# A change to a kernel

A Trainium2 kernel in Tile. Each change is traced through the code before it is run; then its result is given, and at the end why.

## The inputs

From the reference program:

~~~python
kernel_name = 'mk_gps_d1_gnn_r8_59c911'
~~~

The reference program's inputs, by name, type and shape:

~~~text
x: float32 [1250, 768]
src: int32 [21250]
dst: int32 [21250]
L0_gnn_norm_g: float32 [768]
L0_gnn_norm_b: float32 [768]
L0_gnn_W1: float32 [768, 768]
L0_gnn_a_src1: float32 [4, 192]
L0_gnn_a_dst1: float32 [4, 192]
L0_gnn_b1: float32 [768]
L0_gnn_W2: float32 [768, 192]
L0_gnn_a_src2: float32 [2, 96]
L0_gnn_a_dst2: float32 [2, 96]
L0_gnn_b2: float32 [192]
L0_gnn_Wu: float32 [960, 768]
L0_gnn_bu: float32 [768]
L0_mix_kqv_w: float32 [2304, 768]
L0_mix_kqv_b: float32 [2304]
L0_mix_proj_w: float32 [768, 768]
L0_mix_proj_b: float32 [768]
L0_mix_w: float32 [12, 32, 64]
L0_ffn_router_w: float32 [8, 768]
L0_ffn_w1: float32 [8, 256, 768]
L0_ffn_w2: float32 [8, 768, 256]
~~~

## The kernel

This version passes the check below. Parts that the changes do not touch are left out, as marked.

~~~python
from contextlib import ExitStack
import concourse.bass as bass
import concourse.tile as tile
from concourse import mybir
from concourse.masks import make_identity
from concourse._compat import with_exitstack
from concourse.bass_types import dram_disjoint_views
F32 = mybir.dt.float32
BF16 = mybir.dt.bfloat16
I32 = mybir.dt.int32
I16 = mybir.dt.int16
AF = mybir.ActivationFunctionType
ALU = mybir.AluOpType
AX = mybir.AxisListType
PSUM = bass.MemoryType.PSUM
N = 1250
D = 768
P = 125
NT = N // P
# ... lines 20 to 23 left out
NE, FI = 8, 256
NQ = NE + (2 * (P * NT // 2 - P) + P * NT + NE * (P - 1)) // P
DX = D + 2
NQ1 = (2 * N + NE * P // 2) // P
# ... lines 28 to 33 left out
NCH = NEDGE // P
# ... lines 35 to 39 left out
HW = HALF + 1
# ... lines 41 to 46 left out
GW = 198
HC = 196
CH = C1 // 2
# ... lines 50 to 59 left out
):
# ... lines 61 to 99 left out
    resp = ctx.enter_context(tc.tile_pool(name="resp", bufs=1))
    acc = resp.tile([P, NT, H1 * GW], F32, name="acc")
# ... lines 102 to 115 left out
    def transposed(psum, in_tile, cols, emit, tag, rows=P, bufs=None):
        for b0 in range(0, len(cols), 4):
            n = min(4, len(cols) - b0)
            pt = psum.tile([128, 4, P], F32, tag="tr", name=f"tr_{tag}_{b0}", bufs=bufs)
# ... lines 120 to 199 left out
    for name in ("dst", "src"):
        e_f = edc.tile([P, NCH], F32, name=f"{name}_f")
        edges[name] = e_f
        for c0, n in ((0, 128), (128, NCH - 128)):
            e_r = wgc.tile([128, P], F32, tag="er", name=f"er_{name}_{c0}", bufs=1)
            nc.vector.tensor_copy(e_r[:n, :], e_is[name, c0][:n, :])
            pt = ps.tile([P, 128], F32, tag="tr", name=f"pt_{name}_{c0}")
# ... lines 207 to 223 left out
    nc.vector.tensor_scalar(hi, edges["dst"], float(P), None, op0=ALU.subtract)
    nc.vector.tensor_tensor(off[:, 1, : NCH - SLACK], hi[:, : NCH - SLACK], mid[:, SLACK:], ALU.is_ge)
    nc.vector.tensor_reduce(bad[:, NT : NT + 1], off.rearrange("p a c -> p (a c)"), AX.X, ALU.max)
    def with_loops(rows, t):
        own = rows[:, t * P : (t + 1) * P]
        nc.vector.tensor_tensor(own, own, identb, ALU.add)
    def masked(pool, rows, t, bufs=None):
# ... lines 231 to 237 left out
    def adjacency():
        pe, due = {}, []
        first = {t: min(c for c in range(NCH) if t in tiles_of(c)) for t in range(NT)}
        last = {t: max(c for c in range(NCH) if t in tiles_of(c)) for t in range(NT)}
# ... lines 242 to 254 left out
        def turned_counts(t, cf):
            with_loops(cf, t)
            masked(adp, cf, t, bufs=1)
            for u0 in range(0, NT, 4):
                n = min(4, NT - u0)
                pt = ps.tile([128, 4, P], F32, tag="tr", name=f"ct_{t}_{u0}")
# ... lines 261 to 264 left out
        def later(c, fn, *args):
            due.append((c, fn, args))
        def chain(t, c):
            pi = counted(t)
            def second():
                cf = parted(t, pi)
                later(c + 7, turned_counts, t, cf)
            later(c + 3, second)
        for c in range(NCH):
# ... lines 274 to 286 left out
            for i, t in enumerate(tl):
                if c == first[t]:
                    pe[t] = ps.tile([P, 512], F32, tag="pe", name=f"pe_{t}")
                nc.tensor.matmul(
                    pe[t][:, : TH + 1], oh_d[:, i * P : (i + 1) * P], oh_s, start=(c == first[t]), stop=(c == last[t])
                )
                if c == last[t]:
                    later(c + 1, chain, t, c + 1)
            yield
        while due:
            due.sort(key=lambda d: d[0])
            d = due.pop(0)
            d[1](*d[2])
    steps = adjacency()
    def adj(n=NCH):
        for _ in range(n):
            if next(steps, 0) == 0:
# ... lines 304 to 306 left out
    for h in range(H2):
        for i in range(2):
            pr = wg.tile([CH, 2 * H1, C2], F32, tag="wT", name=f"pr_{h}_{i}", bufs=3)
            nc.vector.tensor_tensor(
                pr, R[:, :, h * (C2 + 1) : h * (C2 + 1) + C2],
                a2[:, i, h * C2 : (h + 1) * C2].unsqueeze(1).to_broadcast([CH, 2 * H1, C2]), ALU.mult,
            )
            nc.vector.tensor_reduce(R[:, :, score_col[h][i] : score_col[h][i] + 1], pr, AX.X, ALU.add)
# ... lines 315 to 322 left out
    for h in range(H1):
        wT = []
        for j in range(2):
            wT.append(wg.tile([CH, D], F32, tag="wT", name=f"wT_{h}_{j}", bufs=3))
            q0 = (2 * h + j) * CH
            for b0, n in ((0, 4), (4, 2)):
                pt = ps.tile([128, 4, 128], F32, tag="tr", name=f"w1t_{h}_{j}_{b0}")
                for i in range(n):
                    nc.tensor.transpose(pt[:CH, i, :], w1_sb[:, b0 + i, q0 : q0 + CH], ident)
# ... lines 332 to 342 left out
        for i, cb in enumerate((c1b, c0b)):
            pc = ps.tile([P, GW], F32, tag="ac", name=f"pc_{h}_{i}")
            for j in range(2):
                nc.tensor.matmul(
                    pc, vv[:, 2 * h + j, i : i + 1].to_broadcast([CH, P]), R[:, 2 * h + j, :],
# ... lines 348 to 351 left out
    for q in range(2 * H1):
        nc.tensor.matmul(
            pc2, b1T[:, q : q + 1].to_broadcast([CH, P]), R[:, q, :HC], start=(q == 0), stop=(q == 2 * H1 - 1)
# ... lines 355 to 360 left out
    def normalised(g):
        t0, t1 = g * GT, (g + 1) * GT
        for t in range(t0, t1):
            stats_of(ln, acc[:, t, :D], mv1[:, t, :], f"a{t}")
        rs1 = rstd_of(ln, mv1, "a", t0, t1)
        for t in range(t0, t1):
            xn = acc[:, t, :D]
            nc.vector.tensor_scalar(
                xn, xn, mv1[:, t, 0:1], rs1[:, t - t0 : t - t0 + 1], op0=ALU.subtract, op1=ALU.mult
            )
    def by_features(g):
        for t in range(g * GT, (g + 1) * GT):
            def keep_xn(b0, n, pt, t=t):
                nc.scalar.copy(xnT[:, b0 : b0 + n, t * P : (t + 1) * P], pt[:, :n, :])
            transposed(ps, acc[:, t, :D], BLOCKS, keep_xn, f"xn{t}")
    def spread(pool, psum, v, n, dram, r0, name):
        pt = psum.tile([128, 128], F32, tag="tr", name=f"pt_{name}")
# ... lines 378 to 388 left out
    def bounds(pool, psum, s, mx, heads, row0, name):
# ... lines 390 to 393 left out
        nc.vector.tensor_tensor(ab[:, :, 0, :], s[:, :, 1, :], mt, ALU.subtract)
        nc.vector.scalar_tensor_tensor(ab[:, :, 1, :], s[:, :, 1, :], SLOPE, mt, op0=ALU.mult, op1=ALU.subtract)
        spread(pool, psum, ab.rearrange("p h a t -> p (h a t)"), heads * 2 * NT, ab_d, row0, f"ab_{name}")
    def projected(pool, w_sb, part, g, tag, pump):
        pT = pool.tile([128, KD, GN], F32, tag="pT", name=f"pT_{tag}_{g}", bufs=1)
        sT = pool.tile([128, KD, GN], F32, tag="sT", name=f"sT_{tag}_{g}", bufs=1)
        for f0 in range(0, KD, 2):
            pk = pump.psum.tile([128, 2, GN], F32, tag="pk", name=f"pk_{tag}_{g}_{f0}")
# ... lines 402 to 415 left out
    class Pump:
        def __init__(self, psum, fn=lambda: None):
            self.psum, self.fn = psum, fn
# ... lines 419 to 421 left out
    with tc.tile_pool(name="kpp", bufs=1) as kpp:
# ... lines 423 to 433 left out
        for t in range(NT):
            stats_of(ln, acc[:, t, :D], mv2[:, t, :], f"b{t}")
# ... lines 436 to 438 left out
        for g in range(NG):
            kT, k2T = projected(kt, wk_sb, 0, g, "k", Pump(ps, lambda: adj(6)))
            for tt in range(GT):
# ... lines 442 to 448 left out
                nc.scalar.activation(kp, pkp.rearrange("p f m -> p (f m)"), AF.Exp)
# ... lines 450 to 455 left out
        nc.vector.tensor_reduce(nbad, pb, AX.X, ALU.add)
# ... lines 457 to 462 left out
        for t0, n in ((0, 4), (4, 4), (8, 2)):
            pst = ps.tile([2 * H1, 4 * P], F32, tag="tr", name=f"pst_{t0}")
# ... lines 465 to 476 left out
        def score_of(cb):
            return cb.rearrange("p (h c) -> p h c", c=GW)[:, :, HC : HC + 2].unsqueeze(3).to_broadcast(four)
        def of_tokens(v):
            return v.unsqueeze(1).unsqueeze(1).to_broadcast(four)
# ... lines 481 to 489 left out
        def maxima():
            for h0 in range(0, H1, 2):
                rows1 = rwp.tile([P, 2, N], F32, tag="rows", name=f"rows1_{h0}")
                for i in range(2):
                    nc.sync.dma_start(out=rows1[:, i, :], in_=to_all(sr_d, (h0 + i) * N, [[1, N]]))
                for t in range(NT):
                    nm = rwp.tile([P, N], BF16, tag="nm", name=f"nmr_{h0}_{t}", bufs=2)
                    nc.sync.dma_start(out=nm, in_=nm_d[t])
                    for i in range(2):
                        greatest(rwp, nm, rows1[:, i, :], mx1[:, h0 + i, t : t + 1], f"{t}_{h0 + i}")
                        yield
# ... lines 501 to 508 left out
        for r in range(3):
            pt = ps.tile([128, 128], F32, tag="tr", name=f"pks_{r}")
# ... lines 511 to 513 left out
        for k in range(KD):
            pS = ps.tile([128, NF], F32, tag="ac", name=f"pS_{k}")
            for t in range(NT):
                nc.tensor.matmul(pS, acc[:, t, k * 128 : (k + 1) * 128], kps[t], start=(t == 0), stop=(t == NT - 1))
            nc.scalar.copy(sT_[:, k, :], pS)
            for _ in range(4 if k >= 2 else 0):
                next(mxs, 0)
# ... lines 521 to 537 left out
    for t in range(NT):
        tmp = gt_.tile([P, H1 * GW], F32, tag="tmp", name=f"tmp_{t}")
        nc.vector.scalar_tensor_tensor(tmp, c1b, am2[:, t : t + 1], c0b, op0=ALU.mult, op1=ALU.add)
        for hf in range(2):
# ... lines 542 to 547 left out
            nc.vector.scalar_tensor_tensor(
                acc[:, t, cs], pg, rs2[:, t : t + 1], tmp[:, cs], op0=ALU.mult, op1=ALU.add
            )
            for _ in range(2 if hf else 1):
                next(mxs, 0)
        av = acc[:, t, :].rearrange("p (h c) -> p h c", c=GW)
        nc.gpsimd.memset(av[:, :, HC : HC + 1], 1.0)
    for _ in mxs:
        pass
    order_.__exit__(None, None, None)
    closed(gtp_, w12p_)
    def projected_values(psum, pj_sb):
        for r in range(3):
            for hf in range(2):
                pm = psum.tile([128, 384], F32, tag="ac", name=f"pm_{r}_{hf}")
# ... lines 563 to 569 left out
    def query(pool, psum, g, pump):
        qT, q2T = projected(pool, wq_sb, 1, g, "q", pump)
        for r in range(3):
            gs = slice(g * GN, (g + 1) * GN)
            pq = psum.tile([128, GN], F32, tag="ac", name=f"pq_{g}_{r}")
# ... lines 575 to 578 left out
            nc.scalar.activation(qpn[:, r, gs], pq, AF.Exp)
            pd = psum.tile([128, GN], F32, tag="ac", name=f"pd_{g}_{r}")
# ... lines 581 to 583 left out
            nc.vector.reciprocal(den, den)
# ... lines 585 to 591 left out
    with tc.If(flag > 0):
        with tc.tile_pool(name="gd", bufs=1) as gd, tc.tile_pool(name="ps_g", bufs=1, space=PSUM) as ps_g:
            for own, other in (("dst", "src"), ("src", "dst")):
                up = gd.tile([P, NCH], F32, tag="up", name=f"g_up_{own}")
                nc.vector.tensor_scalar(up, edges[other], float(HALF), None, op0=ALU.is_ge)
                gmod = gd.tile([P, NCH], F32, tag="gmod", name=f"g_mod_{own}")
                nc.vector.scalar_tensor_tensor(gmod, up, -float(HALF), edges[other], op0=ALU.mult, op1=ALU.add)
                gw = gd.tile([P, NCH], F32, tag="gw", name=f"g_wgt_{own}")
                nc.vector.tensor_scalar(gw, up, float(GBASE - 1), 1.0, op0=ALU.mult, op1=ALU.add)
                for tiles in PASSES:
                    nt = len(tiles)
                    sums = gd.tile([P, 2, 2, HW], F32, tag="acc", name=f"acc_{own}_{tiles[0]}")
                    nc.gpsimd.memset(sums[:, :nt], 0.0)
                    c = 0
                    for gi, size in enumerate(GROUPS):
                        pg = [
                            ps_g.tile([P, 2, 512], F32, tag=f"pg{i}", name=f"pg_{own}_{tiles[i]}_{gi}")
                            for i in range(nt)
                        ]
                        for j in range(size):
                            gs = gd.tile([P, HW], BF16, tag="gs", name=f"gs_{own}_{tiles[0]}_{c}", bufs=2)
# ... lines 613 to 615 left out
                            gt = gd.tile([P, 2 * P], BF16, tag="gt", name=f"gt_{own}_{tiles[0]}_{c}", bufs=2)
                            nc.vector.tensor_scalar(
                                gt[:, : nt * P], iota[:, tiles[0] * P : (tiles[0] + nt) * P],
                                edges[own][:, c : c + 1], None, op0=ALU.is_equal,
# ... lines 620 to 627 left out
                        for i in range(nt):
                            pi = gd.tile([P, HW], I32, tag="gpi", name=f"gpi_{own}_{tiles[i]}_{gi}")
                            nc.scalar.copy(pi.rearrange("p (a c) -> p a c", a=2), pg[i][:, :, :HB])
                            two = gd.tile([P, 2, HW], I32, tag="two", name=f"two_{own}_{tiles[i]}_{gi}")
                            nc.vector.tensor_scalar(two[:, 0, :], pi, GBASE - 1, None, op0=ALU.bitwise_and)
                            nc.vector.tensor_scalar(two[:, 1, :], pi, 12, None, op0=ALU.logical_shift_right)
                            nc.vector.tensor_tensor(sums[:, i], sums[:, i], two, ALU.add)
                    for i, t in enumerate(tiles):
                        full = gd.tile([P, N], F32, tag="full", name=f"full_{own}_{t}")
                        nc.vector.tensor_copy(full.rearrange("p (a c) -> p a c", a=2), sums[:, i, :, :HALF])
                        with_loops(full, t)
                        if own == "src":
# ... lines 640 to 650 left out
    TH_ = NT // 2
    HN = TH_ * P
    pa_, ps_pa = opened(name="ps_pa", bufs=1, space=PSUM)
    def attend(pool, s, sx, rowt, h, u, hf, hv, cw, pas, tag):
        e1 = pool.tile([P, HN], F32, tag="e1", name=f"e1_{tag}_{h}_{hf}_{u}", bufs=2)
        nc.scalar.activation(e1, rowt[:, 0, :], AF.Exp, bias=s[:, h, 0, u : u + 1])
        e2 = pool.tile([P, HN], F32, tag="e2", name=f"e2_{tag}_{h}_{hf}_{u}", bufs=2)
        nc.scalar.activation(e2, rowt[:, 1, :], AF.Exp, bias=sx[:, h, u : u + 1])
# ... lines 659 to 665 left out
    def row_tile(pool, h0, h, hf, tag):
        rowt = pool.tile([P, 2, HN], F32, tag="rowt", name=f"rowt_{tag}_{h}_{hf}", bufs=2)
        nc.sync.dma_start(out=rowt, in_=to_all(ab_d, ((h0 + h) * 2) * N + hf * HN, [[N, 2], [1, HN]]))
# ... lines 669 to 673 left out
    def first_layer():
        for h in range(H1):
            for hf in range(2):
                rowt = row_tile(gap, 0, h, hf, "a")
                pas = [ps_pa.tile([P, 256], F32, tag=f"pa{i}", name=f"pa_a_{h}_{hf}_{i}") for i in range(TH_)]
                for u in range(NT):
                    attend(gap, s1, s1x, rowt, h, u, hf, acc[:, u, h * GW : h * GW + HC + 1], HC + 1, pas, "a")
                    yield
                for i in range(TH_):
                    t = hf * TH_ + i
                    rden = gap.tile([P, 1], F32, tag="rden", name=f"rden_a_{h}_{t}", bufs=2)
                    nc.vector.reciprocal(rden, pas[i][:, HC : HC + 1])
# ... lines 686 to 688 left out
    q1_, q1 = opened(name="q1", bufs=1)
    fl = first_layer()
    for g in range(NG):
        query(q1, ps_b, g, Pump(ps_b, lambda: [next(fl, 0) for _ in range(2)]))
    pj_sb = weight(mw, proj_wT, "pj_sb", nc.sync)
    for _ in range(8):
        next(fl, 0)
    projected_values(ps_b, pj_sb)
    wu_sb = weight(mw, Wu[0:D, :], "wu_sb", nc.sync)
    for _ in fl:
        pass
# ... lines 700 to 718 left out
    psc_, ps_c = opened(name="ps_c", bufs=1, space=PSUM)
    def updates():
        for t in range(NT):
# ... lines 722 to 724 left out
            po = ps_c.tile([P, 2, 512], F32, tag="po", name=f"po_{t}")
            ts = slice(t * P, (t + 1) * P)
            for hf in range(2):
# ... lines 728 to 732 left out
                yield
            nc.scalar.copy(acc[:, t, :D].rearrange("p (a c) -> p a c", a=2), po[:, :, :384])
            nc.gpsimd.tensor_tensor(acc[:, t, :D], acc[:, t, :D], xr, ALU.add)
# ... lines 736 to 745 left out
    with tc.manual_schedule(engines={ET.PE, ET.Activation}):
        for _ in range(9):
            next(ups, 0)
        bounds(g2m, ps_c, s2, mx2, H2, H1 * 2 * NT, "g2")
        for _ in range(3):
            next(ups, 0)
    pcs = ps_c.tile([P, NE], F32, tag="tr", name="pcs")
# ... lines 753 to 764 left out
    def second_layer(h, hf):
        rowt = row_tile(gap, H1, h, hf, "b")
        pas = [ps_pa.tile([P, 256], F32, tag=f"pa{i}", name=f"pa_b_{h}_{hf}_{i}") for i in range(TH_)]
        for u in range(NT):
            attend(gap, s2, s2x, rowt, h, u, hf, h2[:, u, h * (C2 + 1) : (h + 1) * (C2 + 1)], C2 + 1, pas, "b")
            yield
        for i in range(TH_):
# ... lines 772 to 775 left out
            nc.vector.reciprocal(rden, pas[i][:, C2 : C2 + 1])
            nc.vector.tensor_scalar(o2s[t][:, h * C2 : (h + 1) * C2], pas[i][:, :C2], rden, None, op0=ALU.mult)
    oTs = {}
    def out_turned(psum, t, bufs=None):
# ... lines 780 to 783 left out
        transposed(psum, o2s[t], [(0, C2), (C2, C2)], keep_o2, f"o2{t}", bufs=bufs)
        oTs[t] = oT
    def updated(psum, t):
        oT = oTs.pop(t)
        po = psum.tile([P, 2, 512], F32, tag="po", name=f"po2_{t}", bufs=1)
# ... lines 789 to 794 left out
        xa = acc[:, t, :D].rearrange("p (a c) -> p a c", a=2)
        nc.vector.tensor_tensor(xa, po[:, :, :384], xa, ALU.add)
        stats_of(g2p, acc[:, t, :D], mv3[:, t, :], f"c{t}")
    x2Ts = {}
    def update_turned(psum, t, bufs=None):
# ... lines 800 to 802 left out
        transposed(psum, acc[:, t, :D], BLOCKS, keep_xm, f"xm{t}", bufs=bufs)
        x2Ts[t] = xT
    def logits(pl, t):
        xT = x2Ts.pop(t)
        for k in range(KD):
            nc.tensor.matmul(pl, xT[:, k, :], rw[:, k, :], start=(k == 0), stop=(k == KD - 1))
    rs3s = {}
    def stored(hf):
        t0, t1 = hf * TH_, (hf + 1) * TH_
        rs3 = rs3s[hf] = rstd_of(small, mv3, "c", t0, t1)
        nc.vector.tensor_copy(acc[:, t0:t1, D : D + 1], mv3[:, t0:t1, 0:1])
        nc.vector.tensor_copy(acc[:, t0:t1, D + 1 : DX], rs3.unsqueeze(2))
        for t in range(t0, t1):
            nc.sync.dma_start(out=x2_t[:, t, :], in_=acc[:, t, :DX])
            if not hf:
                nc.sync.dma_start(out=xh_t[:, t, :], in_=acc[:, t, :DX])
    for h in range(H2):
        for u, _ in enumerate(second_layer(h, 0)):
            if u % 5 in (1, 3):
                next(ups, 0)
    for _ in ups:
        pass
    closed(oup_, qpp_, mw_, mop_, xnp_)
    rtc = ctx.enter_context(tc.tile_pool(name="rtc", bufs=1))
    ew1p = ctx.enter_context(tc.tile_pool(name="ew1p", bufs=1))
    ew1 = ew1p.tile([128, NE, KD, FI], F32, name="ew1")
    for e_ in range(NE):
        nc.sync.dma_start(out=ew1[:, e_], in_=w1T[e_].rearrange("(k p) i -> p k i", p=128))
    share = rtc.tile([P, NQ], F32, name="share")
    take = rtc.tile([P, 3, NQ], I32, name="take")
    whose = rtc.tile([P, NQ], I32, name="whose")
    used = rtc.tile([1, 1], I32, name="used")
# ... lines 835 to 840 left out
    places = rtc.tile([P, NQ], F32, name="places")
    nc.gpsimd.iota(places, pattern=[[1, NQ]], base=0, channel_multiplier=0, allow_small_or_imprecise_dtypes=True)
# ... lines 843 to 846 left out
    nc.vector.tensor_tensor(low_i[:, 0, :], ids_i, low_i[:, 1, :], ALU.subtract)
# ... lines 848 to 851 left out
    before = rtc.tile([P, NE, NE], F32, name="before")
    nc.gpsimd.memset(before, 0.0)
    for i in range(1, NE):
        nc.gpsimd.memset(before[:, i, 0:i], 1.0)
    lg = rtc.tile([P, NT, NE], F32, name="lg")
    rank = rtc.tile([P, NT, NE], F32, name="rank")
    sel = rtc.tile([P, NT, NE], F32, name="sel")
    pick = rtc.tile([P, NT, 2, NE], F32, name="pick")
    pos = rtc.tile([P, NT, NE], F32, name="pos")
# ... lines 861 to 872 stand in the diff
        for b in bufs:
            nc.gpsimd.memset(b[:, :pad, :], 0.0)
        nc.gpsimd.memset(bufs[0][:, pad : pad + 1, :], start)
        src_v = v if len(v.shape) > 2 else v.unsqueeze(2)
        nc.vector.tensor_copy(bufs[0][:, pad + 1 :, :], src_v[:, : n - 1, :])
        step, cur = 1, 0
        while step < n:
            a, b = bufs[cur], bufs[1 - cur]
            nc.vector.tensor_tensor(b[:, pad:, :], a[:, pad:, :], a[:, pad - step : pad + n - step, :], ALU.add)
            step, cur = 2 * step, 1 - cur
        return bufs[cur][:, pad:, :]
    def picked(i, hs, v, of):
        n = hs.stop - hs.start
        each2 = rtc.tile([P, NT, 2, NE], F32, tag="each2", name=f"each2_{i}_{hs.start}")
        nc.vector.tensor_tensor(each2[:, :n], of[:, hs], v, ALU.mult)
# ... lines 888 to 906 stand in the diff
        nc.vector.tensor_scalar(sel[:, hs], rank[:, hs], 2.0, None, op0=ALU.is_lt)
        yield
        pcum = psum.tile([P, 2, TH_, NE], F32, tag="rt" if hf else "tr", name=f"pcum_{hf}", bufs=1)
        nc.tensor.matmul(pcum[:, 0], upper, sel[:, hs], start=True, stop=True)
        nc.tensor.matmul(pcum[:, 1], ones[:P, :P], sel[:, hs], start=True, stop=True)
        for k in range(2):
# ... lines 913 to 919 stand in the diff
        if hf:
            nc.vector.tensor_tensor(cum, cum, first.unsqueeze(1).to_broadcast(three), ALU.add)
        nc.vector.tensor_tensor(loads[hf], cum[:, TH_ - 1, :], tot[:, TH_ - 1, :], ALU.add)
        nc.vector.tensor_tensor(pos[:, hs], pcum[:, 0], cum, ALU.add)
        picked(0, hs, pos[:, hs].unsqueeze(2).to_broadcast([P, TH_, 2, NE]), pick)
        over2 = rtc.tile([P, TH_ * 2, NT - 1], F32, tag="over2", name=f"over2_{hf}")
        nc.vector.tensor_tensor(
            over2, at[:, 0, hs].rearrange("p t k -> p (t k)").unsqueeze(2).to_broadcast([P, TH_ * 2, NT - 1]),
            tens[:, 1:].unsqueeze(1).to_broadcast([P, TH_ * 2, NT - 1]), ALU.is_ge,
        )
        nc.vector.tensor_reduce(nth[:, hs].rearrange("p t k -> p (t k)"), over2, AX.X, ALU.add)
        nc.vector.scalar_tensor_tensor(r_[:, hs], nth[:, hs], -float(P), at[:, 0, hs], op0=ALU.mult, op1=ALU.add)
    def rows_of(hf):
        hs = slice(hf * TH_, (hf + 1) * TH_)
        nc.vector.tensor_tensor(
            oh_r[:, hf * NT : (hf + 1) * NT, :],
            r_[:, hs].rearrange("p t k -> p (t k)").unsqueeze(2).to_broadcast([P, NT, P]),
            col.unsqueeze(1).to_broadcast([P, NT, P]), ALU.is_equal,
        )
    def first_tiles(psum):
        h0, two0 = slice(0, TH_), [P, TH_, 2, NE]
        nc.vector.tensor_scalar(first, loads[0], float(P), None, op0=ALU.max)
        m0 = rtc.tile([P, TH_, 2], F32, name="m0")
        nc.vector.tensor_scalar(m0, nth[:, h0], 1.0, None, op0=ALU.is_lt)
        pick0 = rtc.tile(two0, F32, name="pick0")
        nc.vector.tensor_tensor(pick0, pick[:, h0], m0.unsqueeze(3).to_broadcast(two0), ALU.mult)
        what0 = rtc.tile([P, TH_ * 2, 2, NE], BF16, name="what0")
        for i in range(2):
            nc.vector.tensor_tensor(
# ... lines 949 to 962 stand in the diff
            out_turned(ps_c, t)
            updated(ps_c, t)
            yield
        stored(0)
        for t in range(TH_):
            update_turned(ps_c, t)
            yield
            pl = ps_c.tile([P, NE], F32, tag="tr", name=f"plg_{t}")
            logits(pl, t)
            nc.scalar.copy(lraw[:, t, :], pl)
# ... lines 973 to 979 stand in the diff
            next(fh, 0)
# ... lines 981 to 994 stand in the diff
        )
# ... lines 996 to 1002 stand in the diff
            nc.scalar.activation(xm, xg[:, :D], AF.Identity, bias=nb, scale=xg[:, D + 1 : DX])
        else:
            nc.vector.tensor_scalar(
                xm, xg[:, :D], xg[:, D : D + 1], xg[:, D + 1 : DX], op0=ALU.subtract, op1=ALU.mult
            )
        xms[q] = xm
    def turned(q):
        xT = exa.tile([128, KD, P], F32, tag="xTe", name=f"xTe_{q}")
        def keep_x(b0, n, pt):
# ... lines 1012 to 1018 stand in the diff
            e_r = nc.values_load(
                whose[0:1, q : q + 1], engines=[mybir.EngineType.PE], min_val=0, max_val=NE - 1,
                skip_runtime_bounds_check_because="a count of experts, at most NE - 1 by the min above",
            )
            whose_r[q] = bass.ds(e_r, 1)
        xT = xts.pop(q)
        ph = ps_x.tile([P, FI], F32, tag="ph", name=f"ph_{q}", bufs=2)
        for k in range(KD):
            nc.tensor.matmul(
# ... lines 1028 to 1037 stand in the diff
        def keep_h(b0, n, pt):
            if q < NE:
                nc.scalar.copy(hT, pt[:, :n, :])
            else:
# ... lines 1042 to 1075 stand in the diff
    ntl = rtc.tile([P, NE], F32, name="ntl")
    q_ = rtc.tile([P, NT, 2], F32, name="q_")
    slot = rtc.tile([P, NT, 2], F32, name="slot")
    later = rtc.tile([P, NT, 2], F32, name="later")
    end = rtc.tile([P, NE], F32, name="end")
# ... lines 1081 to 1089 stand in the diff
        nc.vector.tensor_tensor(
            dst.rearrange("p (t k) q -> p t k q", k=2), oh, v.unsqueeze(3).to_broadcast(list(oh.shape)), ALU.mult
# ... lines 1092 to 1098 stand in the diff
        plist = ps_x.tile([P, 2, w], F32, tag="rt", name=f"plist_{q0}")
        for i in range(NT * 2):
            nc.tensor.matmul(plist, oh_r[:, i, :], what[:, i], start=(i == 0), stop=(i == NT * 2 - 1))
        nc.vector.tensor_copy(list_i[:, :, q0:q1], plist)
        nc.vector.tensor_tensor(take[:, 0, q0:q1], list_i[:, 0, q0:q1], list_i[:, 1, q0:q1], ALU.add)
        big_e = [P, w, NE]
        past = rtc.tile(big_e, F32, tag="past", name=f"past_{q0}")
        nc.vector.tensor_tensor(
            past, places[:, q0:q1].unsqueeze(2).to_broadcast(big_e), end.unsqueeze(1).to_broadcast(big_e), ALU.is_gt
        )
# ... lines 1109 to 1131 stand in the diff
        nc.vector.tensor_tensor(share[:, q0:q1], share[:, q0:q1], lists[:, 0, :], ALU.add)
        goal = rtc.tile([P, 2, w], F32, tag="goal", name=f"goal_{q0}")
        nc.vector.scalar_tensor_tensor(
            goal[:, 0, :], lists[:, 4, :], float(P), lists[:, 5, :], op0=ALU.mult, op1=ALU.add
        )
        nc.vector.tensor_tensor(goal[:, 1, :], list_i[:, 0, q0:q1], list_i[:, 1, q0:q1], ALU.add)
        nc.vector.scalar_tensor_tensor(
            goal, goal, -BIG, lists[:, 3:4, :].to_broadcast([P, 2, w]), op0=ALU.add, op1=ALU.mult
        )
        nc.vector.tensor_scalar(take[:, 1:3, q0:q1], goal, BIG, None, op0=ALU.add)
    def routed():
# ... lines 1143 to 1155 stand in the diff
        nc.vector.tensor_tensor(
            over, loads[1].unsqueeze(2).to_broadcast([P, NE, NT - 1]),
            tens[:, 1:].unsqueeze(1).to_broadcast([P, NE, NT - 1]), ALU.is_gt,
        )
        nc.vector.tensor_reduce(ntl, over, AX.X, ALU.add)
        beg = scan(ntl, NE, 4, "beg", float(NE - 1))
# ... lines 1162 to 1199 stand in the diff
        picked(2, slice(0, NT), comb.unsqueeze(2).to_broadcast(two), pick)
        rest = at[:, 2]
        for i in range(3):
            nc.vector.tensor_copy(parts[i], rest)
            if i < 2:
                nxt = rtc.tile([P, NT, 2], F32, name=f"rest_{i}")
# ... lines 1206 to 1212 stand in the diff
        po = ps_x.tile([P, 2, 512], F32, tag="po", name=f"po3_{q}")
        for hf in range(2):
            for c in range(2):
                nc.tensor.matmul(
                    po[:, hf, :384], hT[:, c, :],
                    ew2[:, e_r, c, hf * 384 : (hf + 1) * 384].rearrange("p o n -> p (o n)"),
                    start=(c == 0), stop=(c == 1),
                )
        y = exb.tile([P, D], F32, tag="y", name=f"y_{q}", bufs=3)
        nc.scalar.activation(
            y.rearrange("p (a c) -> p a c", a=2), po[:, :, :384], AF.Copy, scale=share[:, q : q + 1]
        )
        if keep:
            nc.sync.dma_start(out=y_d[q * P : (q + 1) * P, :], in_=y)
        kept[q] = y
        nc.vector.tensor_tensor(xg[:, :D], xg[:, :D], y, ALU.add)
        sums[q] = xg[:, :D]
    def fetch_half(q):
        if q > 0:
            nc.gpsimd.indirect_dma_start(
                out=halves[:, q % BEHIND, :], out_offset=None, in_=y_d[0 : q * P, :],
                in_offset=bass.IndirectOffsetOnAxis(ap=take[:, 1, q : q + 1], axis=0),
                bounds_check=q * P - 1, oob_is_err=False,
            )
    def hand_out(q):
        fin = sums.pop(q)
        if q > 0:
            nc.vector.tensor_tensor(fin, fin, halves[:, q % BEHIND, :], ALU.add)
        return nc.gpsimd.indirect_dma_start(
            out=outs[q][:, :], out_offset=bass.IndirectOffsetOnAxis(ap=take[:, 2, q : q + 1], axis=0),
            in_=fin, in_offset=None, bounds_check=N - 1, oob_is_err=False,
# ... lines 1244 to 1302 stand in the diff
            asked += 1
        if asked < NQ1 and asked - given < BEHIND:
            continue
        final = hand_out(given)
        given += 1
    manual_.__exit__(None, None, None)
    with tc.issue_after(final.ins):
# ... lines 1310 to 1326 stand in the diff
            hand_out(q)
def kernel(**inputs):
    import numpy as np
    import concourse.bacc as bacc
    from concourse.bass_utils import run_bass_kernel_spmd
    a = {k.removeprefix("L0_gnn_"): np.asarray(v) for k, v in inputs.items()}
    kqv_b = a["L0_mix_kqv_b"]
    laid = {
# ... lines 1335 to 1361 left out
    for name, v in laid.items():
        v = np.ascontiguousarray(v)
        arrays[f"in_{name}"] = v
        args.append(nc.dram_tensor(f"in_{name}", v.shape, mybir.dt.from_np(v.dtype), kind="ExternalInput").ap())
    args.append(nc.dram_tensor("out_0", (N, D), F32, kind="ExternalOutput").ap())
# ... lines 1367 to 1370 left out
~~~

## The check

Each version is built for the chip and then run in the instruction-level simulator with its race detector on. The run must end, and the outputs must be finite and agree with the reference within bounds. A version can fail by a data race, a semaphore race, a deadlock, NaN or inf, wrong values, a read of memory that it has not written, or a refusal by the build. The simulator fills memory that was never written with NaN and refuses most reads of bytes that still belong to an earlier tile. Tile gives a tile its slot at its first write; tiles of one tag take their slots in the order in which the code first writes them, while other ready work may be reordered; a deadlock over slots is found when the kernel is built.

## Change 1, to the kernel above

~~~diff
--- before.py
+++ after.py
@@ -861,12 +861,18 @@
     at = rtc.tile([P, 3, NT, 2], F32, name="at")
     nth = rtc.tile([P, NT, 2], F32, name="nth")
     r_ = rtc.tile([P, NT, 2], F32, name="r_")
-    oh_r = rtc.tile([P, NT * 2, P], BF16, name="oh_r")
+    big = rtc.tile([P, 5 * DX], F32, name="big")
+    def carved(o, a, b, c=None):
+        v = big.bitcast(BF16)[:, o : o + a * b * (c or 1)]
+        return v.rearrange("p (a b) -> p a b", a=a) if c is None else v.rearrange("p (a b c) -> p a b c", a=a, b=b)
+    oh_r = carved(0, NT * 2, P)
     pickb = rtc.tile([P, NT, 2, NE], F32, name="pickb")
     nthq = rtc.tile([P, NT, 2], F32, name="nthq")
     first = rtc.tile([P, NE], F32, name="first")
     list_i = rtc.tile([P, 2, NQ], F32, name="list_i")
     loads = [rtc.tile([P, NE], F32, name=f"load_{i}") for i in range(2)]
+    red = rtc.tile([P, 4, NT], F32, name="red")
+    prob = rtc.tile([P, NT, NE], F32, name="prob")
     def scan(v, n, pad, name, start=0.0):
         w = v.shape[2] if len(v.shape) > 2 else 1
         bufs = [rtc.tile([P, pad + n, w], F32, tag=f"{name[:3]}{i}", name=f"{name}_{i}") for i in range(2)]
@@ -888,19 +894,22 @@
         nc.vector.tensor_reduce(at[:, i, hs, :], each2[:, :n], AX.X, ALU.add)
     def placed(psum, hf, pl):
         hs = slice(hf * TH_, (hf + 1) * TH_)
-        three, big = [P, TH_, NE], [P, TH_, NE, NE]
+        three, big8 = [P, TH_, NE], [P, TH_, NE, NE]
         off = rtc.tile(three, F32, tag="off", name=f"off_{hf}")
         nc.vector.tensor_tensor(
             off, mv3[:, hs, 0:1].to_broadcast(three), csum.unsqueeze(1).to_broadcast(three), ALU.mult
         )
         nc.vector.tensor_tensor(off, pl, off, ALU.subtract)
         nc.vector.tensor_tensor(lg[:, hs], off, rs3s[hf].unsqueeze(2).to_broadcast(three), ALU.mult)
-        cmp = rtc.tile(big, F32, tag="cmp", name=f"cmp_{hf}")
-        eq = rtc.tile(big, F32, tag="eq", name=f"eq_{hf}")
-        others = lg[:, hs].unsqueeze(2).to_broadcast(big)
-        own = lg[:, hs].unsqueeze(3).to_broadcast(big)
+        if hf:
+            nc.vector.tensor_reduce(red[:, 0, :], lg, AX.X, ALU.max)
+            nc.vector.tensor_tensor(prob, lg, red[:, 0, :].unsqueeze(2).to_broadcast([P, NT, NE]), ALU.subtract)
+            nc.scalar.activation(prob, prob, AF.Exp)
+        cmp, eq = (big[:, 3010 + 320 * i : 3330 + 320 * i].rearrange("p (t a b) -> p t a b", t=TH_, a=NE) for i in range(2))
+        others = lg[:, hs].unsqueeze(2).to_broadcast(big8)
+        own = lg[:, hs].unsqueeze(3).to_broadcast(big8)
         nc.vector.tensor_tensor(eq, others, own, ALU.is_equal)
-        nc.vector.tensor_tensor(eq, eq, before.unsqueeze(1).to_broadcast(big), ALU.mult)
+        nc.vector.tensor_tensor(eq, eq, before.unsqueeze(1).to_broadcast(big8), ALU.mult)
         nc.vector.tensor_tensor(cmp, others, own, ALU.is_gt)
         nc.vector.tensor_tensor(cmp, cmp, eq, ALU.add)
         nc.vector.tensor_reduce(rank[:, hs], cmp, AX.X, ALU.add)
@@ -913,7 +922,6 @@
             nc.vector.tensor_scalar(pick[:, hs, k, :], rank[:, hs], float(k), None, op0=ALU.is_equal)
         if hf:
             nc.scalar.copy(pickb[:, hs], pick[:, hs])
-            yield
         tot = rtc.tile(three, F32, tag="tot", name=f"tot_{hf}")
         nc.vector.tensor_copy(tot, pcum[:, 1])
         cum = scan(tot, TH_, 4, f"cum_{hf}")
@@ -949,14 +957,15 @@
                 what0[:, :, i, :].rearrange("p (t k) e -> p t k e", k=2), pick0,
                 ids[:, i, h0].unsqueeze(2).unsqueeze(3).to_broadcast(two0), ALU.mult,
             )
-        plist = psum.tile([P, 2, NE], F32, tag="tr", name="plist_0")
+        nc.vector.tensor_tensor(pickb[:, h0], pick[:, h0], pick0, ALU.subtract)
+        picked(1, h0, places[:, :NE].unsqueeze(1).unsqueeze(1).to_broadcast(two0), pick0)
+        nc.vector.tensor_tensor(nthq[:, h0], nth[:, h0], at[:, 1, h0], ALU.add)
+        yield
+        plist = psum.tile([P, 2, NE], F32, tag="tr", name="plist_0", bufs=3)
         for i in range(TH_ * 2):
             nc.tensor.matmul(plist, oh_r[:, i, :], what0[:, i], start=(i == 0), stop=(i == TH_ * 2 - 1))
         nc.vector.tensor_copy(list_i[:, :, :NE], plist)
         nc.vector.tensor_tensor(take[:, 0, :NE], list_i[:, 0, :NE], list_i[:, 1, :NE], ALU.add)
-        nc.vector.tensor_tensor(pickb[:, h0], pick[:, h0], pick0, ALU.subtract)
-        picked(1, h0, places[:, :NE].unsqueeze(1).unsqueeze(1).to_broadcast(two0), pick0)
-        nc.vector.tensor_tensor(nthq[:, h0], nth[:, h0], at[:, 1, h0], ALU.add)
     lraw = rtc.tile([P, TH_, NE], F32, name="lraw")
     def first_half():
         for t in range(TH_):
@@ -973,7 +982,6 @@
         for _ in placed(ps_c, 0, lraw):
             pass
         rows_of(0)
-        first_tiles(ps_c)
     fh = first_half()
     for h in range(H2):
         for _ in second_layer(h, 1):
@@ -981,14 +989,17 @@
     for _ in fh:
         pass
     closed(gap_, pa_, psc_)
-    AHEAD, BEHIND, LAG = 4, 3, 7
+    AHEAD, BEHIND, LAG = 6, 3, 6
     exa = ctx.enter_context(tc.tile_pool(name="exa", bufs=2))
     ps_x = ctx.enter_context(tc.tile_pool(name="ps_x", bufs=1, space=PSUM))
-    whose_r, xgs, xms, xts, hws, hts, sums, kept = {}, {}, {}, {}, {}, {}, {}, {}
+    whose_r, xgs, xms, xts, phs, hws, hts, sums, kept = {}, {}, {}, {}, {}, {}, {}, {}, {}
     outs = dram_disjoint_views(out, NQ)
-    room = [acc[:, t, :DX] for t in range(NT)]
-    def gather(q):
-        xg = room[q % len(room)]
+    spare = exa.tile([P, 3, DX], F32, name="spare", bufs=1)
+    room = [acc[:, t, :DX] for t in range(TH_)] + [spare[:, i, :] for i in range(3)]
+    room += [acc[:, t, :DX] for t in range(TH_, NT)] + [big[:, i * DX : (i + 1) * DX] for i in range(5)]
+    assert len(room) == 18
+    def gather(q, xg=None):
+        xg = room[q % len(room)] if xg is None else xg
         nc.gpsimd.indirect_dma_start(
             out=xg, out_offset=None, in_=xh_d[:, :] if q < NE else x2_d[:, :],
             in_offset=bass.IndirectOffsetOnAxis(ap=take[:, 0, q : q + 1], axis=0),
@@ -996,7 +1007,7 @@
         xgs[q] = xg
     def normed(q):
         xg = xgs[q]
-        xm = exa.tile([P, D], F32, tag="xm", name=f"xme_{q}")
+        xm = exa.tile([P, D], F32, tag="xm", name=f"xme_{q}", bufs=1)
         if q < NE:
             nb = exa.tile([P, 1], F32, tag="nb", name=f"nb_{q}")
             nc.vector.scalar_tensor_tensor(nb, xg[:, D : D + 1], -1.0, xg[:, D + 1 : DX], op0=ALU.mult, op1=ALU.mult)
@@ -1012,7 +1023,7 @@
             nc.scalar.copy(xT[:, b0 : b0 + n, :], pt[:, :n, :])
         transposed(ps_x, xms.pop(q), BLOCKS, keep_x, f"xe{q}", bufs=3)
         xts[q] = xT
-    def hidden(q):
+    def products(q):
         if q < NE:
             whose_r[q] = slice(q, q + 1)
         else:
@@ -1028,10 +1039,12 @@
                 ph, xT[:, k, :], ew1[:, whose_r[q], k, :].rearrange("p o i -> p (o i)"),
                 start=(k == 0), stop=(k == KD - 1),
             )
-        sg = exa.tile([P, FI], F32, tag="sg", name=f"sg_{q}", bufs=1)
-        nc.scalar.activation(sg, ph, AF.Sigmoid)
+        phs[q] = ph
+    def gated(q):
+        ph = phs.pop(q)
         hw = exa.tile([P, FI], F32, tag="hw", name=f"hw_{q}")
-        nc.vector.tensor_tensor(hw, sg, ph, ALU.mult)
+        nc.scalar.activation(hw, ph, AF.Sigmoid)
+        nc.vector.tensor_tensor(hw, hw, ph, ALU.mult)
         hws[q] = hw
     def hidden_turned(q):
         hT = exa.tile([128, 2, P], F32, tag="hT", name=f"hT_{q}", bufs=LAG + 1)
@@ -1042,34 +1055,42 @@
                 nc.vector.tensor_copy(hT, pt[:, :n, :])
         transposed(ps_x, hws.pop(q), [(0, 128), (128, 128)], keep_h, f"he{q}", bufs=3)
         hts[q] = hT
-    for q in range(TH_):
-        gather(q)
     manual_ = tc.manual_schedule(engines={ET.PE, ET.DVE, ET.Activation, ET.Pool})
     manual_.__enter__()
     plg = ps_x.tile([P, TH_, NE], F32, tag="rt", name="plg")
+    ft = first_tiles(ps_x)
     for i in range(TH_ + 3):
         if i < TH_:
             out_turned(ps_x, TH_ + i, bufs=3)
+        if i == 0:
+            next(ft)
         if 2 <= i <= TH_ + 1:
             update_turned(ps_x, TH_ + i - 2, bufs=3)
+        if i == TH_ + 1:
+            stored(1)
         if 1 <= i <= TH_:
             updated(ps_x, TH_ + i - 1)
+        if i == 1:
+            for _ in ft:
+                pass
+            for q in range(NE):
+                gather(q)
         if i >= 3:
             logits(plg[:, i - 3, :], TH_ + i - 3)
         if i == TH_:
-            stored(1)
-            for q in range(TH_, NE):
-                gather(q)
-        if i >= TH_:
-            normed(i - TH_)
+            normed(0)
+        if i == TH_ + 1:
+            turned(0)
+            normed(1)
+        if i == TH_ + 2:
+            turned(1)
+            normed(2)
     closed(g2p_, h2p_, cntp_)
     ew2p = ctx.enter_context(tc.tile_pool(name="ew2p", bufs=1, side="right"))
     ew2 = ew2p.tile([128, NE, 2, D], F32, name="ew2")
     for e_ in range(NE):
         nc.sync.dma_start(out=ew2[:, e_], in_=w2T[e_].rearrange("(c p) n -> p c n", p=128))
     exb = ctx.enter_context(tc.tile_pool(name="exb", bufs=1))
-    more_room = exb.tile([P, 3, DX], F32, name="more_room")
-    room += [more_room[:, i, :] for i in range(3)]
     halves = exb.tile([P, BEHIND, D], F32, name="halves")
     nc.gpsimd.memset(halves, 0.0)
     over = rtc.tile([P, NE, NT - 1], F32, name="over")
@@ -1081,9 +1102,9 @@
     parts = [rtc.tile([P, NT, 2], BF16, name=f"part_{i}") for i in range(3)]
     two = [P, NT, 2, NE]
     def told(oh, q0, q1):
-        big_q = [P, NT, 2, q1 - q0]
+        big_q = list(oh.shape)
         nc.vector.tensor_tensor(
-            oh, q_.unsqueeze(3).to_broadcast(big_q),
+            oh, q_[:, : big_q[1]].unsqueeze(3).to_broadcast(big_q),
             places[:, q0:q1].unsqueeze(1).unsqueeze(1).to_broadcast(big_q), ALU.is_equal,
         )
     def listed(dst, oh, v):
@@ -1092,7 +1113,7 @@
         )
     def tokens(oh, q0, q1):
         w = q1 - q0
-        what = rtc.tile([P, NT * 2, 2, w], BF16, tag="what", name=f"what_{q0}")
+        what = carved(4900, NT * 2, 2, w)
         for i in range(2):
             listed(what[:, :, i, :], oh, ids[:, i, :].unsqueeze(2).to_broadcast([P, NT, 2]))
         yield
@@ -1109,23 +1130,22 @@
         own_e = rtc.tile([P, w], F32, tag="own_e", name=f"own_e_{q0}")
         nc.vector.tensor_reduce(own_e, past, AX.X, ALU.add)
         nc.vector.tensor_scalar(whose[:, q0:q1], own_e, float(NE - 1), None, op0=ALU.min)
-    def roles(oh, q0, q1):
+    def roles(oh, q0, q1, o, n):
         w = q1 - q0
-        more = rtc.tile([P, NT * 2, 6, w], BF16, tag="more", name=f"more_{q0}")
+        more = carved(o, n * 2, 6, w)
         for i in range(3):
-            listed(more[:, :, i, :], oh, parts[i])
-        yield
-        listed(more[:, :, 3, :], oh, later)
+            listed(more[:, :, i, :], oh, parts[i][:, :n])
+        listed(more[:, :, 3, :], oh, later[:, :n])
         for i, v in ((4, q_), (5, r_)):
             for k in range(2):
                 nc.vector.tensor_tensor(
                     more[:, :, i, :].rearrange("p (t k) q -> p t k q", k=2)[:, :, k, :], oh[:, :, k, :],
-                    v[:, :, 1 - k : 2 - k].to_broadcast([P, NT, w]), ALU.mult,
+                    v[:, :n, 1 - k : 2 - k].to_broadcast([P, n, w]), ALU.mult,
                 )
         yield
         pmore = ps_x.tile([P, 6, w], F32, tag="rt", name=f"pmore_{q0}")
-        for i in range(NT * 2):
-            nc.tensor.matmul(pmore, oh_r[:, i, :], more[:, i], start=(i == 0), stop=(i == NT * 2 - 1))
+        for i in range(n * 2):
+            nc.tensor.matmul(pmore, oh_r[:, i, :], more[:, i], start=(i == 0), stop=(i == n * 2 - 1))
         lists = rtc.tile([P, 6, w], F32, tag="lists", name=f"lists_{q0}")
         nc.vector.tensor_copy(lists, pmore)
         nc.vector.tensor_tensor(share[:, q0:q1], lists[:, 1, :], lists[:, 2, :], ALU.add)
@@ -1143,13 +1163,6 @@
         pl = placed(ps_x, 1, plg)
         next(pl)
         yield
-        next(pl)
-        def each(v):
-            return v.unsqueeze(2).to_broadcast([P, NT, NE])
-        red = rtc.tile([P, 4, NT], F32, name="red")
-        nc.vector.tensor_reduce(red[:, 0, :], lg, AX.X, ALU.max)
-        nc.vector.tensor_tensor(lg, lg, each(red[:, 0, :]), ALU.subtract)
-        nc.scalar.activation(lg, lg, AF.Exp)
         for _ in pl:
             pass
         yield
@@ -1162,38 +1175,38 @@
         picked(1, slice(0, NT), beg.rearrange("p e o -> p o e").unsqueeze(1).to_broadcast(two), pickb)
         nc.vector.tensor_tensor(q_[:, :TH_], nthq[:, :TH_], at[:, 1, :TH_], ALU.add)
         nc.vector.tensor_tensor(q_[:, TH_:], nth[:, TH_:], at[:, 1, TH_:], ALU.add)
+        rows_of(1)
         yield
-        rows_of(1)
-        oh_q = rtc.tile([P, NT, 2, NQ1], BF16, tag="oh_q", name="oh_q")
-        told(oh_q[:, :, :, NE:], NE, NQ1)
-        tk = tokens(oh_q[:, :, :, NE:], NE, NQ1)
+        oh_b = carved(5540, NT, 2, NQ1 - NE)
+        told(oh_b, NE, NQ1)
+        nc.vector.tensor_tensor(end, beg.rearrange("p e o -> p (e o)"), ntl, ALU.add)
+        tk = tokens(oh_b, NE, NQ1)
         next(tk)
-        nc.vector.tensor_tensor(end, beg.rearrange("p e o -> p (e o)"), ntl, ALU.add)
+        def each(v):
+            return v.unsqueeze(2).to_broadcast([P, NT, NE])
+        nc.vector.tensor_reduce(red[:, 1, :], prob, AX.X, ALU.add)
+        nc.vector.reciprocal(red[:, 2, :], red[:, 1, :])
+        nc.vector.tensor_tensor(prob, prob, each(red[:, 2, :]), ALU.mult)
+        imp = rtc.tile([P, NE], F32, name="imp")
+        nc.vector.tensor_reduce(imp, prob.rearrange("p t e -> p e t"), AX.X, ALU.add)
         yield
         for _ in tk:
             pass
-        nc.vector.tensor_scalar(used, end[0:1, NE - 1 : NE], 1.0, None, op0=ALU.add)
-        yield
-        nc.vector.tensor_reduce(red[:, 1, :], lg, AX.X, ALU.add)
-        nc.vector.reciprocal(red[:, 2, :], red[:, 1, :])
-        nc.vector.tensor_tensor(lg, lg, each(red[:, 2, :]), ALU.mult)
-        imp = rtc.tile([P, NE], F32, name="imp")
-        nc.vector.tensor_reduce(imp, lg.rearrange("p t e -> p e t"), AX.X, ALU.add)
         pim = ps_x.tile([P, NE], F32, tag="rt", name="pim")
         nc.tensor.matmul(pim, ones[:P, :P], imp, start=True, stop=True)
+        nc.vector.tensor_scalar(used, end[0:1, NE - 1 : NE], 1.0, None, op0=ALU.add)
         nc.vector.scalar_tensor_tensor(slot, q_, float(P), r_, op0=ALU.mult, op1=ALU.add)
         for k in range(2):
             nc.vector.tensor_tensor(later[:, :, k], slot[:, :, k], slot[:, :, 1 - k], ALU.is_gt)
-        told(oh_q[:, :, :, :NE], 0, NE)
         run = rtc.tile([P, NE], F32, name="run")
         nc.vector.tensor_scalar(run, pim, 1.0, 1.0 - 0.9, op0=ALU.subtract, op1=ALU.mult)
         nc.vector.tensor_scalar(run, run, 1.0, 0.01, op0=ALU.add, op1=ALU.add)
-        yield
         rrun = rtc.tile([P, NE], F32, name="rrun")
         nc.vector.reciprocal(rrun, run)
-        comb = rtc.tile([P, NT, NE], F32, name="comb")
-        nc.vector.tensor_tensor(lg, lg, rrun.unsqueeze(1).to_broadcast([P, NT, NE]), ALU.mult)
-        nc.vector.tensor_tensor(comb, sel, lg, ALU.mult)
+        nc.vector.tensor_tensor(prob, prob, rrun.unsqueeze(1).to_broadcast([P, NT, NE]), ALU.mult)
+        yield
+        comb = lg
+        nc.vector.tensor_tensor(comb, sel, prob, ALU.mult)
         nc.vector.tensor_reduce(red[:, 3, :], comb, AX.X, ALU.add)
         nc.vector.reciprocal(red[:, 3, :], red[:, 3, :])
         nc.vector.tensor_tensor(comb, comb, each(red[:, 3, :]), ALU.mult)
@@ -1206,7 +1219,15 @@
                 nc.vector.tensor_tensor(nxt, rest, parts[i], ALU.subtract)
                 rest = nxt
         yield
-        for _ in roles(oh_q, 0, NQ1):
+        oh_a = carved(6180, TH_, 2, NE)
+        told(oh_a, 0, NE)
+        first_ones = roles(oh_a, 0, NE, 2500, TH_)
+        next(first_ones)
+        yield
+        for _ in first_ones:
+            pass
+        yield
+        for _ in roles(oh_b, NE, NQ1, 2980, NT):
             yield
     def halved(q, keep=True):
         e_r, xg, hT = whose_r.pop(q), xgs.pop(q), hts.pop(q)
@@ -1244,59 +1265,41 @@
         )
     rt = routed()
     next(rt)
-    turned(0)
-    turned(1)
-    hidden(0)
+    products(0)
     done, given, got, asked = 0, 0, NE, 0
     for k in range(NQ1):
-        two_of_them = LAG <= k and done < k + 1
-        if k < LAG:
-            next(rt, 0)
-            if k + 3 < NQ1:
-                normed(k + 3)
+        gated(k)
+        if k + 2 < NQ1:
             turned(k + 2)
-            hidden_turned(k)
-            hidden(k + 1)
-            if k == 3:
-                while got < NE + 4:
-                    gather(got)
-                    got += 1
-            elif k > 3 and got < len(room):
-                gather(got)
-                got += 1
-            continue
-        if k == LAG:
-            for _ in rt:
-                pass
-        last = k + 2 >= NQ1
-        pair = done < k
-        hidden_turned(k)
+        next(rt, 0)
+        n = min(2, k - done) if k >= LAG else 0
+        if k == NQ1 - 1:
+            n = 1
+        if n and k > LAG:
+            halved(done)
+            done, n = done + 1, n - 1
         if k + 3 < NQ1:
             normed(k + 3)
-        if pair or k == NQ1 - 2:
+        if k + 1 < NQ1:
+            products(k + 1)
+        if n:
             halved(done)
             done += 1
-        if k + 1 < NQ1:
-            if not pair and not last:
-                turned(k + 2)
-            hidden(k + 1)
-        if done <= k:
-            halved(done, keep=done < NQ1 - 1)
-            done += 1
-        if pair and k + 2 < NQ1:
-            turned(k + 2)
+        hidden_turned(k)
         while asked < done - 1:
             if asked - given == BEHIND:
                 hand_out(given)
                 given += 1
             fetch_half(asked)
             asked += 1
-        if given == 0:
+        if given == 0 < done:
             hand_out(given)
             given += 1
-        while got < min(given + len(room), k + 1 + AHEAD + 1, NQ1):
+        while k >= 3 and got < min(given + len(room), k + 1 + AHEAD, NQ1):
             gather(got)
             got += 1
+    halved(NQ1 - 1, keep=False)
+    assert done == NQ1 - 1
     while given < NQ1:
         if asked < NQ1 and asked - given < BEHIND:
             fetch_half(asked)
@@ -1310,17 +1313,20 @@
         more_tiles = nc.values_load(used[0:1, 0:1], min_val=0, max_val=NQ)
     with tc.If(more_tiles > NQ1):
         nc.sync.dma_start(out=y_d[(NQ1 - 1) * P : NQ1 * P, :], in_=kept[NQ1 - 1])
-        oh_m = rtc.tile([P, NT, 2, NQ - NQ1], BF16, tag="oh_q", name="oh_m")
+        for i in range(2):
+            rows_of(i)
+        oh_m = carved(5540, NT, 2, NQ - NQ1)
         told(oh_m, NQ1, NQ)
-        for gen in (tokens(oh_m, NQ1, NQ), roles(oh_m, NQ1, NQ)):
+        for gen in (tokens(oh_m, NQ1, NQ), roles(oh_m, NQ1, NQ, 2980, NT)):
             for _ in gen:
                 pass
         for q in range(NQ1, NQ):
-            gather(q)
+            gather(q, acc[:, q - NQ1, :DX])
         for q in range(NQ1, NQ):
             normed(q)
             turned(q)
-            hidden(q)
+            products(q)
+            gated(q)
             hidden_turned(q)
             halved(q, keep=q < NQ - 1)
             fetch_half(q)
~~~

### Trace

1. The diff, hunk by hunk.
   - `oh_r` becomes a bf16 view inside a new tile `big` (`[P, 5*DX]` F32). `red` is hoisted, and `prob` is a new tile.
   - `placed`: `cmp`/`eq` move into `big`, the max/exp work moves here, and one `yield` goes.
   - `first_tiles`: becomes a generator, with `plist_0` in tag `tr`, bufs=3.
   - `first_half`: no longer calls `first_tiles`.
   - `AHEAD, LAG` become 6, 6. `room` has 18 entries, 5 of them in `big`. `spare` replaces `more_room`.
   - `xm` goes to bufs=1. `hidden` is split into `products` and `gated`, and `sg` goes.
   - The preamble loop is reordered, with gathers 0 to 7 at i == 1.
   - `told`, `tokens` and `roles` use carved views, and `roles` loses one `yield`.
   - `routed` is re-segmented and the main loop rewritten.
   - The `If` tail rebuilds `oh_r` and gathers into `acc`.

2. Constants. NQ = 8 + (2*(625-125) + 1250 + 992)//125 = 8 + 3242//125 = 33. NQ1 = (2500 + 500)//125 = 24. DX = 770. `big` is 3850 F32, or 7700 bf16 elements per partition.

3. Map of `big` in bf16 elements.
   - `oh_r = carved(0, 20, 125)` is 0..2500.
   - `carved(2500, 10, 6, 8)` for the first roles is 2500..2980.
   - `carved(2980, 20, 6, 16)` is 2980..4900.
   - `what = carved(4900, 20, 2, 16)` is 4900..5540.
   - `oh_b` is 5540..5860 and `oh_a` 6180..6260.
   - `cmp`, `eq` are F32 3010..3650, which is 6020..7300.
   
   `oh_a` overlaps `cmp`, but it is written long after the rank reduction that reads `cmp`. The other views are disjoint. The gather slots `big[:, i*DX:(i+1)*DX]` cover everything, slot i being bf16 1540*i..1540*(i+1).

4. Preamble. At i = 0 `next(ft)` builds `what0` from `oh_r`'s first half's companions, and at i = 1 the rest writes `take[:, 0, :NE]` before `gather(0..7)`. Those use rooms 0..7: `acc` tiles 0..4 and `spare`. `stored(0)` ran in `first_half`, so tiles 0..4 were sent out before, and Tile orders that DMA read before the gather. `stored(1)` at i = 6 comes after `updated` for t = 9 at i = 5. Closed.

5. `xm` with one slot: `normed(0)` at i = 5, `turned(0)` then `normed(1)` at i = 6, `turned(1)` then `normed(2)` at i = 7. In the loop `turned(k + 2)` precedes `normed(k + 3)`. Each reader is issued before the next writer. No cycle.

6. `ph` has two slots: `gated(k)` pops `phs[k]` before `products(k + 1)`. PSUM in the printed ps_x tags: ph 2, tr 3, rt 1, po 2 banks, 8 in all. `hT` has LAG + 1 = 7 slots: at k = 6, `halved(0)` is issued before `hidden_turned(6)`. Closed.

7. `done` by hand: k = 6 gives 1, k = 7 gives 3, 8 gives 5, 9 gives 7, 10 gives 9, 11 gives 11. At k = 12 n = 1 and done = 12. After k = 23 done = 23, satisfying `assert done == NQ1 - 1` placed after `halved(23)`, since `halved` itself does not bump `done`. Closed.

8. Segments of `routed`, counting its yields.
   - (1) after `next(pl)`.
   - (2) after draining `pl`.
   - (3) after `rows_of(1)`.
   - (4) after `imp`.
   - (5) after the token lists and `prob * rrun`.
   - (6) after `parts`.
   - (7) after `next(first_ones)`.
   - (8) after `first_ones` is drained.
   - (9) at the yield inside `roles(oh_b, ...)`, before its `pmore`.
   - The tenth call runs the `pmore` matmuls for q 8..23.
   
   The call before the loop reaches (1), so call k reaches (k + 2): k = 3 reaches (5), k = 6 reaches (8), k = 7 reaches (9), k = 8 runs the last matmuls.

9. Are the list values ready for their users? `take[:, 0, 8:24]` is written in segment 5 at k = 3, and `while k >= 3` starts gathers after `next(rt, 0)` in that trip. `share[:, 0]` is written in segment 8 at k = 6, before `halved(0)`. `share[:, 8]` is first used at k = 10. These close.

10. Does a gather reach `big` while `oh_r` is still to be read? The bound is `got < min(given + len(room), k + 1 + AHEAD, NQ1)`, that is k + 7 in trips 3 to 7 (`given` is 0 until `hand_out(0)` makes it 1 at k = 6). The trips are: k = 3 gathers 8, 9; k = 4 gathers 10; k = 5 gathers 11; k = 6 gathers 12; k = 7 gathers 13.
    Room index 13 follows 5 + 3 + 5 entries, so `room[13]` is `big[:, 0:770]`, bf16 0..1540. That is `oh_r` chunks i = 0..11 and part of chunk 12.

11. The conflict follows. `gather(13)` is issued at the end of trip k = 7. At k = 8 the tenth call executes `nc.tensor.matmul(pmore, oh_r[:, i, :], more[:, i], ...)` for i = 0..19. No `rows_of` runs between; the only rebuild is in the `If` tail. Tile keeps conflicting accesses to the same bytes of a tile in code order, so the matmul waits for the gather and then reads gathered token rows as bf16. No race and no foreign tile is involved: the bytes are written, but with the wrong content.

12. What is read. Each F32 activation gives two bf16 elements, the low half being mantissa bits. About 770 * 125 = 96,250 low halves are fairly random, and about 1 in 256 has an all-ones exponent: some 376 Inf or NaN entries. Each spoils one row of `pmore`, the one given by its column in the chunk, since Inf or NaN times 0 is NaN, and there are only 125 rows. `lists` copies this, and `share[:, 8:24]` and `take[:, 1:3, 8:24]` derive from it. `halved(8)` at k = 10 scales `y` by `share`, so NaN reaches `y` and `sums`. Some handouts may have garbage indices, but every `y` from q = 8 carries it, and it also reaches `y_d`.

13. The remaining place: the `If` tail calls `rows_of` for both halves, and `oh_m`, `what` and `more` for w = 9 fit their ranges; `gather(q, acc[:, q - NQ1, :DX])` uses tiles 0..8. Closed.

14. Weighing. The overwrite of `oh_r` one trip before its last reading is fixed by code order, hence certain on every schedule. The low-half bit patterns make non-finite numbers far likelier than merely wrong finite ones. The forecast is NaN in the shares and then in the outputs; wrong finite values are the second possibility.

Verdict before the run: it produces NaN or inf (chance of passing: 6 in 100).

### Result

The version produced NaN or inf.

~~~text
NonfiniteError: the PE array's copy of I-21190's weights has 110 nan elements, 0.7040000000000001%
~~~

## Trying a fix

Steps 10 to 12 found this fault: 110 elements at 0.704% make 15,625, the 125 by 125 weights of one `oh_r[:, i, :]`, so I-21190 is likely a `pmore` matmul after `gather(13)`. With `gather(13)` left in trip 7, `room[13]` can instead name bytes of `big` already dead at k = 7.

~~~diff
--- before.py
+++ after.py
@@ -997,5 +997,5 @@
     spare = exa.tile([P, 3, DX], F32, name="spare", bufs=1)
     room = [acc[:, t, :DX] for t in range(TH_)] + [spare[:, i, :] for i in range(3)]
-    room += [acc[:, t, :DX] for t in range(TH_, NT)] + [big[:, i * DX : (i + 1) * DX] for i in range(5)]
+    room += [acc[:, t, :DX] for t in range(TH_, NT)] + [big[:, i * DX : (i + 1) * DX] for i in range(4, -1, -1)]
     assert len(room) == 18
     def gather(q, xg=None):
~~~

`room[13]` becomes bf16 6160 to 7700, holding only `cmp`, `eq` and `oh_a`, last read by k = 5. `gather(14)`, into 4620 to 6160, comes at the end of k = 8, after the last `pmore` matmuls in code order; the slots over `more` and `oh_r` follow later. Count, size and `AHEAD` stay. The first run stopped before the last shares, so a later fault in the rewritten handouts could still show; the recount of `done` found none. Chance of passing: 88 in 100.

The patched version passed the check.

The patched version passed (not run on a chip). It cures the fault: `gather(13)` lands on bytes no longer read, and all 18 slots and `AHEAD` stay, so no part of the change is given up. The forecast's "the slots over `more` and `oh_r` follow later" is inexact: `gather(14)`, into 4620 to 6160, already covers `more`'s last 280 elements, 4620 to 4900. It too comes after their last read.

## Why change 1 failed

A carved view keeps its contents only until the next write to its bytes: dependency tracking orders accesses as the code writes them and saves no old value. That follows from the code's order. Before the change `oh_r` was a tile of its own, and `room` named only slices of `acc` and `more_room`, so no gather could reach it. A chip would likewise read gathered rows where the one-hot rows stood (not run).

The trace in hindsight. The forecast was right, and by the true cause. Step 11 decided it: `gather(13)` falls in trip 7, the last `pmore` matmuls in trip 8. The recounts of steps 3, 8 and 10 hold.

Step 12's "about 1 in 256" is a guess that the result does not match: 15,625 / 2 / 256 is about 31 per weight copy, well short of the count reported. Its path from `pmore` through `share` to `y` was not run, because the simulator stopped at the weights.

The result settles the doubt whether the bit patterns give NaN rather than finite wrong numbers. The trace named no second fault, and none showed when the patched version ran to the end.

To carry over. When a change lays a gather's landing slots over a tile that also holds live operands, work out the trip in which each such slot is filled and the trip of the last read of the operand under it, counting the generator's yields: dependency tracking orders the two accesses as written, but does not keep the old contents.
